# A change to a kernel

A Trainium2 kernel in raw Bass for eight cores. Each change is traced through the code before it is run; then its result is given, and at the end why.

## The inputs

From the reference program:

~~~python
kernel_name = 'mk_recurrent_d1_jaxref_2048_fd1d37'
def setup_inputs(seed: int = 0):
    np.random.seed(seed)
    _w = jnp.asarray
    def _L0_attn_setup():
        import jax, jax.numpy as jnp
        import numpy as np
        N_EMBD = 2048
        N_Q_HEAD = 16
        N_KV_HEADS = 4
        HEAD_SIZE = N_EMBD // N_Q_HEAD
        GROUP = N_Q_HEAD // N_KV_HEADS
        ROPE_BASE = 10000.0
        def apply_rope(x, seq_offset=0):
            B, H, T, D = x.shape
            half = D // 2
            inv_freq = 1.0 / ROPE_BASE ** (jnp.arange(0, half, dtype=jnp.float32) / half)
            pos = jnp.arange(seq_offset, seq_offset + T, dtype=jnp.float32)
            ang = pos[:, None] * inv_freq[None, :]
            cos = jnp.cos(ang)[None, None].astype(x.dtype)
            sin = jnp.sin(ang)[None, None].astype(x.dtype)
            x1, x2 = (x[..., :half], x[..., half:])
            return jnp.concatenate([x1 * cos - x2 * sin, x2 * cos + x1 * sin], axis=-1)
        key = jax.random.key(seed)
        k0, k1, k2, k3, k4 = jax.random.split(key, 5)
        B, T = (4, 2048)
        s = 1.0 / np.sqrt(N_EMBD)
        x = jax.random.normal(k0, (B, T, N_EMBD), dtype=jnp.float32)
        Wq = jax.random.normal(k1, (N_Q_HEAD * HEAD_SIZE, N_EMBD), dtype=jnp.float32) * s
        Wk = jax.random.normal(k2, (N_KV_HEADS * HEAD_SIZE, N_EMBD), dtype=jnp.float32) * s
        Wv = jax.random.normal(k3, (N_KV_HEADS * HEAD_SIZE, N_EMBD), dtype=jnp.float32) * s
        Wp = jax.random.normal(k4, (N_EMBD, N_Q_HEAD * HEAD_SIZE), dtype=jnp.float32) * s
        return {'x': x, 'Wq': Wq, 'Wk': Wk, 'Wv': Wv, 'Wp': Wp}
    _L0_attn_in = _L0_attn_setup()
    def _L0_ffn_setup():
        import jax, jax.numpy as jnp
        import numpy as np
        ZERO_POINT = 128.0
        def _dequant(wq, scale):
            return (wq.astype(jnp.float32) - ZERO_POINT) * scale[:, None]
        key = jax.random.key(seed)
        ks = jax.random.split(key, 7)
        H, I = (2048, 8192)
        B, S = (2, 2048)
        hidden_state = jax.random.normal(ks[0], (B, S, H), dtype=jnp.float32)
        gate_w = jax.random.randint(ks[1], (I, H), 0, 256, dtype=jnp.int32)
        up_w = jax.random.randint(ks[2], (I, H), 0, 256, dtype=jnp.int32)
        down_w = jax.random.randint(ks[3], (H, I), 0, 256, dtype=jnp.int32)
        gate_scale = jax.random.uniform(ks[4], (I,), dtype=jnp.float32) * 0.02
        up_scale = jax.random.uniform(ks[5], (I,), dtype=jnp.float32) * 0.02
        down_scale = jax.random.uniform(ks[6], (H,), dtype=jnp.float32) * 0.02
        return {'hidden_state': hidden_state, 'gate_w': gate_w, 'gate_scale': gate_scale, 'up_w': up_w, 'up_scale': up_scale, 'down_w': down_w, 'down_scale': down_scale}
    _L0_ffn_in = _L0_ffn_setup()
    _d = {
        "L0_attn_x": _L0_attn_in["x"],
        "L0_attn_Wq": _L0_attn_in["Wq"],
        "L0_attn_Wk": _L0_attn_in["Wk"],
        "L0_attn_Wv": _L0_attn_in["Wv"],
        "L0_attn_Wp": _L0_attn_in["Wp"],
        "L0_ffn_gate_w": _L0_ffn_in["gate_w"],
        "L0_ffn_gate_scale": _L0_ffn_in["gate_scale"],
        "L0_ffn_up_w": _L0_ffn_in["up_w"],
        "L0_ffn_up_scale": _L0_ffn_in["up_scale"],
        "L0_ffn_down_w": _L0_ffn_in["down_w"],
        "L0_ffn_down_scale": _L0_ffn_in["down_scale"],
    }
    _x0 = _d["L0_attn_x"]
    _d["L0_attn_x"] = jax.random.normal(jax.random.fold_in(jax.random.key(seed), 1), (8, 2048, 2048), dtype=_x0.dtype)
    del _x0
    return _d
~~~

## The kernel

This version passes the check below. Parts that the changes do not touch are left out, as marked.

~~~python
import numpy as np
from contextlib import ExitStack
import concourse.bass as bass
import concourse.mybir as mybir
from concourse.bass_utils import run_bass_kernel_spmd
from concourse.alu_op_type import AluOpType as OP
F32 = mybir.dt.float32
BF16 = mybir.dt.bfloat16
I32 = mybir.dt.int32
AF = mybir.ActivationFunctionType
AX = mybir.AxisListType.X
T = 2048
CD = 2048
FI = 8192
NT = 16
NCC = 16
NIC = 64
NU = 256
NP = NU // 2
SC = float(1.0 / np.sqrt(128.0))
KB = 1024
SEM_NAMES = (
    ["cst", "msk", "tab", "a_st", "a_mv", "a_sd", "a_rc", "a_mb", "a_xn", "a_tp", "a_ev",
     "kv_mm", "rp", "v_ev", "q_mm", "wv_ld", "prep", "t_sum", "kt_ld", "v_ld",
     "p1", "p2", "p3", "p4", "p5", "p6", "p7", "w_sub", "w_sum",
     "s1", "s5", "r", "q", "c22", "c12", "c21", "ga", "hh",
     "s_mm", "pv_mm", "mx", "nmin", "ex", "lsum", "rcl", "nrm", "y_ev",
     "h_t", "c_mm", "c_ev", "d_mm", "d_sub", "d_sum",
     "d_y1", "d_xa", "d_x1", "d_z1", "d_y2", "d_x2", "d_z2", "d_y3",
     "e_g", "e_sg", "e_o0", "e_o1"]
    + [f"xld{r}" for r in range(4)] + [f"wk_ld{r}" for r in range(4)]
    + [f"cos_ld{r}" for r in range(4)] + [f"q_st{r}" for r in range(4)]
    + [f"k_st{r}" for r in range(4)] + [f"v_st{r}" for r in range(4)]
    + [f"wq_ld{r}" for r in range(2)] + [f"w_ld{r}" for r in range(2)]
    + [f"qp_ld{r}" for r in range(2)] + [f"y_st{r}" for r in range(2)]
    + [f"yc_ld{r}" for r in range(4)]
    + [f"tr{r}" for r in range(4)] + [f"h_st{r}" for r in range(8)]
    + [f"wp_ld{r}" for r in range(8)] + [f"s_st{r}" for r in range(4)]
    + [f"tb_ld{r}" for r in range(11)] + [f"wd_ld{r}" for r in range(3)]
    + [f"xs_ld{r}" for r in range(6)] + [f"o_st{r}" for r in range(4)]
)
TORD = list(range(16)) * 3 + [7, 15, 14, 13, 12, 11, 10, 9, 8, 6, 5, 4, 3, 2, 1, 0]
def unit(u):
    g, tt, h4 = u // 64, TORD[u // 4], u % 4
    return g, tt, h4, 128 * (tt + 1)
def chunks(u):
    s = unit(u)[3]
    return [(0, s)] if s <= 1024 else [(0, 1024), (1024, s)]
CH0 = [0]
TWO0 = [0]
for _u in range(NU):
    CH0.append(CH0[-1] + len(chunks(_u)))
    TWO0.append(TWO0[-1] + (len(chunks(_u)) == 2))
NS = 128
F16 = mybir.dt.float16
YORD = [3, 2, 1, 0]
CJOBS = ([(cb, jc) for cb in range(4) for jc in YORD[0:2]]
         + [(cb, jc) for jc in YORD[2:4] for cb in range(4)]
         + [(cb, jc) for cq in range(1, 4) for jc in YORD for cb in range(4 * cq, 4 * cq + 4)])
CBANK = [5, 7, 6, 0, 1, 2, 3, 4]
def y_last(jc):
    return max(p for p in range(NP) if unit(2 * p)[1] // 4 == jc)
def step(n):
    return n // 4, n // 2, n % 2, n % 4 >= 2
def early(n):
    return [] if n in (32, 64, 96) else [2 * n]
def late(n):
    return [2 * n, 2 * n + 1] if n in (32, 64, 96) else [2 * n + 1]
def h_place(i):
    return ((0, 0), (1, 1), (0, 1), (1, 0))[i]
ND = 64
HBLK = {"T2": 0, "B11": 1, "T1": 2, "T3": 3, "B21": 4, "B22": 5, "T4": 6}
HSLOT = {"B11": 0, "B22": 1, "B21": 3, "T1": 0, "T3": 2, "T2": 1, "T4": 3}
NTB = 11
def dstep(d):
    return d // 32, (d // 8) % 4, d % 8
PARTS = {d: [] for d in range(ND + 1)}
for _i, _qs in enumerate([[0], [1, 2], [3], [4, 5], [6], [7], [], [], [8, 9], [10], [11, 12],
                          [13, 14], [15]]):
    PARTS[25 + _i] += [(0, _q) for _q in _qs]
for _i, _qs in enumerate([[0, 1], [2, 3], [4, 5], [6], [7, 8], [9, 10], [11, 12],
                          [13, 14, 15]]):
    PARTS[57 + _i] += [(1, _q) for _q in _qs]
def buf(half, q):
    if half == 0:
        return q % 2, q // 2 + 1
    return q % 6, q // 6 + 1 + (8 if q % 6 < 2 else 0)
def build_program():
    nc = bass.Bass("TRN2", target_bir_lowering=False)
    es = ExitStack()
    S = {n: es.enter_context(nc.semaphore(n)) for n in SEM_NAMES}
    def din(name, shape, dt):
        return nc.dram_tensor(name, shape, dt, kind="ExternalInput").ap()
    x_d = din("x", [T, CD], F32)
    xT_d = din("xT", [CD, T], F32)
    wk_d = din("wk", [4, 128, 2048], F32)
    wv_d = din("wv", [128, 8192], F32)
    wq_d = din("wq", [16, 128, 2048], F32)
    wp_d = din("wp", [16, 128, 2048], F32)
    gw_d = din("gw", [32, 128, 4096], I32)
    uw_d = din("uw", [32, 128, 4096], I32)
    dw_d = din("dw", [32, 128, 4096], I32)
    gs_d = din("gs", [128, 64], F32)
    us_d = din("us", [128, 64], F32)
    ds_d = din("ds", [128, 16], F32)
    cos_d = din("cost", [128, T], F32)
    sin_d = din("sint", [128, T], F32)
    idn_d = din("idn", [128, 128], BF16)
    idh_d = din("idh", [128, 128], F16)
    msk_d = din("msk", [128, 128], BF16)
    out_d = nc.dram_tensor("out", [CD, T], F32, kind="ExternalOutput").ap()
    h_scr = nc.dram_tensor("h_scr", [2, 4, 7, 128, 4096], BF16, kind="Internal").ap()
    s_scr = nc.dram_tensor("s_scr", [CD, T], BF16, kind="Internal").ap()
    k_scr = nc.dram_tensor("k_scr", [4, 128, T], BF16, kind="Internal").ap()
    v_scr = nc.dram_tensor("v_scr", [4, 128, NT, 128], BF16, kind="Internal").ap()
    q_scr = nc.dram_tensor("q_scr", [4, 128, NT, 4, 128], BF16, kind="Internal").ap()
    y_scr = nc.dram_tensor("y_scr", [4, 16, 128, 512], BF16, kind="Internal").ap()
    def small(name, cols, dt=F32):
        return es.enter_context(nc.sbuf_tensor(name, [128, cols], dt))
# ... lines 120 to 137 left out
    def at(name, kb, cols, dt):
        with ExitStack() as tmp:
            if kb:
                tmp.enter_context(nc.sbuf_tensor(f"pad_{name}", [128, int(kb * KB)],
                                                 mybir.dt.uint8))
            return tmp.enter_context(nc.sbuf_tensor(name, [128, cols], dt))
    def bank(name, b, n, dt=F32):
        with ExitStack() as tmp:
            if b:
                tmp.enter_context(nc.psum_tensor(f"pad_{name}", [128, 512 * b], F32))
            return tmp.enter_context(
                nc.psum_tensor(name, [128, (512 if dt == F32 else 1024) * n], dt))
    XC = [at(f"XC{c}", 16 * c, 8192, F16) for c in range(4)]
# ... lines 151 to 161 left out
    def halves(c):
        return XC[c][:, 0:4096], XC[c][:, 4096:8192]
    TB = [{f"T{i}": at(f"T{i}_{h}", 64 + 32 * h + 8 * (i - 1), 4096, F16)[:]
           for i in range(1, 5)} for h in range(2)]
# ... lines 166 to 170 left out
    E = [at(f"E{r}", 128 + 4 * r, T, BF16) for r in range(2)]
    PT = at("PT", 136, 16 * 256, BF16)
    ga = [at(f"ga{r}", 144 + 2 * r, 512, F32) for r in range(8)]
    KT = at("KT", 176, T, BF16)
    V = at("V", 180, NT * 128, BF16)
# ... lines 176 to 185 left out
    YC = [at(f"YC{c}", (64, 80, 32, 96)[YORD.index(c)], 8192, BF16) for c in range(4)]
    TR = [at(f"TR{r}", (0, 8, 16, 24, 48, 56, 112, 120, 196, 32, 40)[r], 4096, BF16)
          for r in range(NTB)]
    wd = [at(f"wd{r}", (128, 176, 160)[r], 4096, F16) for r in range(3)]
    wz = [at(f"wz{r}", (136, 168)[r], 4096, F16) for r in range(2)]
    acc = [at(f"acc{r}", 64 + 4 * r if r < 12 else 144 + 4 * (r - 12), 1024, F32)
           for r in range(16)]
    sv = [at(f"sv{r}", (184, 186, 12, 20, 28, 52)[r], 1024, BF16) for r in range(6)]
    xs = [at(f"xs{r}", (188, 192, 8, 16, 24, 48)[r], 1024, F32) for r in range(6)]
    tp = [bank(f"tp{r}", 2 * r, 2, F16) for r in range(2)]
    jb = [bank(f"jb{r}", 4 + r, 1) for r in range(4)]
    sc = [bank(f"sc{r}", 2 * r, 2) for r in range(2)]
    o_ps = bank("o_ps", 4, 1)
    X_ps = bank("X_ps", 5, 1)
    Y_ps = bank("Y_ps", 6, 1)
    Z_ps = bank("Z_ps", 7, 1)
    c_ps = [bank(f"c_ps{r}", r, 1) for r in range(8)]
    DY = [bank(f"DY{r}", (5, 0)[r], 1) for r in range(2)]
    DX = [bank(f"DX{r}", (7, 1)[r], 1) for r in range(2)]
    DZ = [bank(f"DZ{r}", (6, 2)[r], 1) for r in range(2)]
    def xcol(cc, t0, n):
        return XC[t0 // 512][:, cc * 512 + t0 % 512:cc * 512 + t0 % 512 + n]
    def y_col(hd, jc):
        return YC[jc][:, hd * 512:hd * 512 + 512]
    def sync_program(e):
        for tt in range(NT):
            if tt >= 4:
                e.wait_ge(S["a_xn"], tt - 3)
            if tt == 8:
                e.wait_ge(S["wv_ld"], 64)
            e.dma_start(xr[tt % 4][:], x_d[tt * 128:(tt + 1) * 128, :]
                        ).then_inc(S[f"xld{tt % 4}"], 16)
        for q in range(64):
            h, jc = q // 4, q % 4
            e.wait_ge(S["rp"], 4 * (16 + q + 1))
            e.dma_start(q_scr[h // 4, :, 4 * jc:4 * jc + 4, h % 4, :],
                        qst[jc][:].rearrange("p (a t) -> p a t", a=4)
                        ).then_inc(S[f"q_st{jc}"], 16)
            if q == 15:
                for r in range(4):
                    e.wait_ge(S[f"k_st{r}"], 64)
                    e.wait_ge(S[f"v_st{r}"], 64)
                e.wait_ge(S["a_xn"], NT)
                load_kt(e, 0)
                load_v(e, 0)
        load_qp(e, 0)
        for n in range(NS):
            if n % 2 == 0 and n // 2 + 1 < 64:
                load_qp(e, n // 2 + 1)
            if n >= 1:
                if n >= 2 and late(n - 1)[0] != 2 * n - 1:
                    transpose_p(e, 2 * n - 2)
                transpose_p(e, 2 * n - 1)
            if n in (32, 64, 96):
                load_kt(e, n // 32)
            if n >= 2:
                store_y(e, n - 2)
            if n >= 1 and step(n - 1)[3]:
                for blk in ("B11", "B22", "B21"):
                    store_h(e, n - 1, blk)
            if n >= 5 and n % 4 in (1, 2):
                for blk in ("T1", "T3", "T2", "T4"):
                    store_h(e, n - 3, blk)
# ... lines 249 to 266 left out
        for r in range(8):
            e.wait_ge(S[f"h_st{r}"], 16 * (32 if r % 4 == 2 else 64))
        e.wait_ge(S["c_mm"], 16)
        for b in range(9):
# ... lines 271 to 277 left out
    def load_tb(e, b):
        ph = b // 7
        e.dma_start(TR[b % NTB][:], h_scr[ph // 4, ph % 4, b % 7]
                    ).then_inc(S[f"tb_ld{b % NTB}"], 16)
    def load_qp(e, b):
        g, tt = b // 16, TORD[b]
        if b >= 2:
            e.wait_ge(S["s_mm"], CH0[4 * (b - 1)])
        if b == 0:
            for r in range(4):
                e.wait_ge(S[f"q_st{r}"], 16 * 16)
        e.dma_start(qp[b % 2][:].rearrange("p (h t) -> p h t", h=4), q_scr[g, :, tt, :, :]
                    ).then_inc(S[f"qp_ld{b % 2}"], 16)
    def load_kt(e, g):
        if g:
            e.wait_ge(S["s_mm"], CH0[64 * g])
        e.dma_start(KT[:], k_scr[g]).then_inc(S["kt_ld"], 16)
    def load_v(e, g):
        if g:
            e.wait_ge(S["pv_mm"], 32 * g)
        e.dma_start(V[:], v_scr[g].rearrange("p b d -> p (b d)")).then_inc(S["v_ld"], 16)
    def transpose_p(e, u):
        g, tt, h4, s = unit(u)
        p = u // 2
        e.wait_ge(S["nrm"], u + 1)
        if p >= 1:
            e.wait_ge(S["pv_mm"], p)
        e.dma_start_transpose(
            PT[:].rearrange("p (b c) -> p b c", b=16)[
                :, 0:tt + 1, (u % 2) * 128:(u % 2) * 128 + 128],
            E[u % 2][:, 0:s]).then_inc(S[f"tr{u % 4}"], 16)
    def store_y(e, p):
        g, tt, h4, s = unit(2 * p)
        e.wait_ge(S["y_ev"], p + 1)
        e.dma_start(y_scr[tt // 4, 4 * g + h4:4 * g + h4 + 2, :,
                          (tt % 4) * 128:(tt % 4) * 128 + 128].rearrange("h p t -> p h t"),
                    ys[p % 2][:].rearrange("p (h t) -> p h t", h=2)
                    ).then_inc(S[f"y_st{p % 2}"], 16)
    def load_yc(e, jc):
        e.wait_ge(S["y_st0"], 16 * (y_last(jc) // 2 + 1))
        e.wait_ge(S["y_st1"], 16 * (y_last(jc) // 2 + 1))
        e.dma_start(YC[jc][:].rearrange("p (h t) -> p h t", h=16),
                    y_scr[jc].rearrange("h p t -> p h t")
                    ).then_inc(S[f"yc_ld{jc}"], 16)
    def store_h(e, n, blk):
        k2, mt, half, up = step(n)
        b, i = 2 * k2 + half, HSLOT[blk]
        if blk[0] == "B":
            e.wait_ge(S["hh"], 4 * b + i + 1)
        else:
            e.wait_ge(S["h_t"], 4 * b + ("T1", "T3", "T2", "T4").index(blk) + 1)
        kk = k2 % 8
        e.dma_start(h_scr[half, k2 // 8, HBLK[blk], :, kk * 512:kk * 512 + 512],
                    hs[4 * half + i][:]).then_inc(S[f"h_st{4 * half + i}"], 16)
    def gpsimd_program(e):
        for j in range(4):
            t = (1, 2, 3, 3)[j]
            e.wait_ge(S[f"xld{t}"], 16)
            e.dma_start(wk[j][:], wk_d[j]).then_inc(S[f"wk_ld{j}"], 16)
        for j in range(4):
            e.wait_ge(S[f"wk_ld{j}"], 16)
            e.dma_start(wv[:, j * 2048:(j + 1) * 2048], wv_d[:, j * 2048:(j + 1) * 2048]
                        ).then_inc(S["wv_ld"], 16)
        e.wait_ge(S["xld3"], 48)
        load_wq(e, 0)
        load_wq(e, 1)
        for h in range(2, 16):
            load_wq(e, h)
            if h == 9:
                load_w(e, 0)
        for n in range(NS):
            if n % 2 == 0 and n // 2 + 1 < 64:
                if n == 0:
                    e.wait_ge(S["q_mm"], 64)
                    e.wait_ge(S["t_sum"], 8)
                else:
                    e.wait_ge(S["p4"], n)
                load_w(e, n // 2 + 1)
            if n == 126:
                e.wait_ge(S["p4"], 126)
                load_wp(e, 0)
                load_wp(e, 1)
            e.wait_ge(S["s5"], n + 1)
            e.wait_ge(S["q"], n + 1)
            e.tensor_tensor(qq[:], qq[:], s5[:], OP.add).then_inc(S["c22"], 1)
            if n == 127:
                load_wp(e, 2)
        load_wp(e, 3)
        e.wait_ge(S["hh"], 4 * 64)
        e.wait_ge(S["c_mm"], 8)
        for cb in range(4, 8):
            load_wp(e, cb)
        e.wait_ge(S["pv_mm"], NP)
        load_wd(e, 0)
        e.wait_ge(S["c_mm"], 16)
        for cb in range(8, 12):
            load_wp(e, cb)
        load_wd(e, 1)
        e.wait_ge(S["c_mm"], 32)
        for cb in range(12, 16):
            load_wp(e, cb)
        e.wait_ge(S["c_mm"], 48)
        load_wd(e, 2)
        for d in range(ND):
            if 1 <= d and d + 2 < ND:
                e.wait_ge(S["d_mm"], 7 * d)
                load_wd(e, d + 2)
            if d == 24:
                load_xs(e, 0, 0)
                load_xs(e, 0, 1)
            if d == 56:
                for q in range(6):
                    load_xs(e, 1, q)
            if d >= 1:
                for part in PARTS[d - 1]:
                    pool_part(e, *part)
        for part in PARTS[ND - 1] + PARTS[ND]:
            pool_part(e, *part)
        for r in range(4):
            e.wait_ge(S[f"o_st{r}"], 16 * 8)
    def pool_part(e, half, q):
        if on_pool(half, q):
            add_x(e, half, q)
        q += 6 if half else 2
        if q < 16:
            load_xs(e, half, q)
    def load_wd(e, d):
        e.dma_start(wd[d % 3][:], dw_d[d % 32]).then_inc(S[f"wd_ld{d % 3}"], 16)
    def part_done(e, g):
        e.wait_ge(S[f"e_o{g % 2}"], g // 2 + 1)
    def load_xs(e, half, q):
        r = buf(half, q)[0]
        if half == 0 and q >= 2:
            part_done(e, q - 2)
        elif half == 0:
            for i in range(4):
                e.wait_ge(S[f"s_st{i}"], 16 * 16)
        elif q < 6:
            part_done(e, 14)
            part_done(e, 15)
            e.wait_ge(S["d_mm"], 7 * 56)
        else:
            part_done(e, 16 + q - 6)
        e.dma_start(xs[r][:], xT_d[q * 128:(q + 1) * 128, half * 1024:(half + 1) * 1024]
                    ).then_inc(S[f"xs_ld{r}"], 16)
        e.dma_start(sv[r][:], s_scr[q * 128:(q + 1) * 128, half * 1024:(half + 1) * 1024]
                    ).then_inc(S[f"xs_ld{r}"], 16)
    def on_pool(half, q):
        return half == 1 and q % 2 == 1
    def add_x(e, half, q):
        g = 16 * half + q
        e.wait_ge(S["e_sg"], g + 1)
        e.tensor_tensor(acc[q][:], acc[q][:], xs[buf(half, q)[0]][:], OP.add
                        ).then_inc(S[f"e_o{g % 2}"], 1)
    def load_wq(e, h):
        if h >= 2:
            e.wait_ge(S["q_mm"], 4 * (h - 1))
        e.dma_start(wq[h % 2][:], wq_d[h]).then_inc(S[f"wq_ld{h % 2}"], 16)
    def load_wp(e, cb):
        e.dma_start(wp[cb % 8][:], wp_d[cb]).then_inc(S[f"wp_ld{cb % 8}"], 16)
    def load_w(e, mt):
        e.dma_start(raw[mt % 2][:], (uw_d if mt % 2 else gw_d)[mt // 2]
                    ).then_inc(S[f"w_ld{mt % 2}"], 16)
    def t_sum(e, i, dst, x, y):
        if i > 1:
            e.wait_ge(S["t_sum"], i - 1)
        e.tensor_tensor(dst, x, y, OP.subtract).then_inc(S["t_sum"], 1)
    def t_sums(e, i):
        a = TB[i // 5]
        if i % 4 == 1:
            t_sum(e, i, a["T1"], a["B12"], a["B11"])
            t_sum(e, i + 1, a["T2"], a["B22"], a["T1"])
        else:
            t_sum(e, i, a["T3"], a["B22"], a["B12"])
            t_sum(e, i + 1, a["T4"], a["B21"], a["T2"])
    def ln_head(e, tt):
        e.wait_ge(S[f"xld{tt % 4}"], 16 * (tt // 4 + 1))
        if tt >= 2:
            e.wait_ge(S["a_mv"], tt - 1)
        for q in range(4):
            e.bn_stats(st[tt % 2][:, 6 * q:6 * q + 6],
                       xr[tt % 4][:, 512 * q:512 * q + 512]).then_inc(S["a_st"], 1)
        e.wait_ge(S["a_st"], 4 * tt + 4)
        if tt >= 4:
            e.wait_ge(S["a_sd"], tt - 3)
            e.wait_ge(S["a_mb"], tt - 3)
        e.bn_aggr(mv[tt % 4][:], st[tt % 2][:]).then_inc(S["a_mv"], 1)
    def ln_tail(e, tt):
        e.wait_ge(S["a_sd"], tt + 1)
        if tt >= 4:
            e.wait_ge(S["a_xn"], tt - 3)
        e.reciprocal(rc[tt % 4][:], sd[tt % 4][:]).then_inc(S["a_rc"], 1)
        e.wait_ge(S["a_rc"], tt + 1)
        e.scalar_tensor_tensor(mb[tt % 4][:], mv[tt % 4][:, 0:1], -1.0, rc[tt % 4][:],
                               OP.mult, OP.mult).then_inc(S["a_mb"], 1)
    def rope(e, i, ps, jc, dst, scale):
# ... lines 474 to 476 left out
        if i >= 2:
            e.wait_ge(S["rp"], 4 * (i - 1))
        e.scalar_tensor_tensor(a[:], ps[:], scale, cos_b[:, c0:c1], OP.mult, OP.mult
                               ).then_inc(S["rp"], 1)
        e.scalar_tensor_tensor(b[0:64, :], ps[64:128, :], scale, sin_b[64:128, c0:c1],
                               OP.mult, OP.mult).then_inc(S["rp"], 1)
        e.scalar_tensor_tensor(b[64:128, :], ps[0:64, :], scale, sin_b[0:64, c0:c1],
                               OP.mult, OP.mult).then_inc(S["rp"], 1)
        e.wait_ge(S["rp"], 4 * i + 3)
        e.tensor_tensor(dst, a[:], b[:], OP.add).then_inc(S["rp"], 1)
    def w_sub(e, mt):
        e.wait_ge(S[f"w_ld{mt % 2}"], 16 * (mt // 2 + 1))
        e.tensor_scalar(raw[mt % 2][:], raw[mt % 2][:], -128.0, None, OP.add
                        ).then_inc(S["w_sub"], 1)
    def w_sums(e, mt, first):
# ... lines 492 to 495 left out
        if first:
# ... lines 497 to 500 left out
            e.tensor_tensor(z2, z1, a11, OP.subtract).then_inc(S["w_sum"], 1)
        else:
            e.tensor_tensor(z3, a11, a21, OP.subtract).then_inc(S["w_sum"], 1)
            e.wait_ge(S["w_sum"], 4 * mt + 2)
            e.tensor_tensor(z4, a12, z2, OP.subtract).then_inc(S["w_sum"], 1)
    def row_max(e, u):
        ch = chunks(u)
        if u >= 4:
            e.wait_ge(S["ex"], CH0[u - 3])
        for i, (a, b) in enumerate(ch):
            e.wait_ge(S["s_mm"], CH0[u] + i + 1)
            dst = nm[u % 4][:] if len(ch) == 1 else nm2[u % 4][:, i:i + 1]
            e.tensor_reduce(dst, sc[(CH0[u] + i) % 2][:, 0:b - a], AX, OP.max,
                            negate=True).then_inc(S["mx"], 1)
# ... lines 515 to 518 left out
    def normalise(e, u):
        ch, s = chunks(u), unit(u)[3]
        e.wait_ge(S["ex"], CH0[u + 1])
        if len(ch) == 2:
# ... lines 523 to 525 left out
            e.reciprocal(rl[u % 4][:], ls[u % 4][:]).then_inc(S["rcl"], 1)
        else:
            e.reciprocal(rl[u % 4][:], ls2[u % 4][:, 0:1]).then_inc(S["rcl"], 1)
        e.wait_ge(S["rcl"], u + 1)
        e.tensor_scalar(E[u % 2][:, 0:s], E[u % 2][:, 0:s], rl[u % 4][:], None,
                        OP.mult).then_inc(S["nrm"], 1)
    def h_part(e, n, i, src):
        k2, mt, half, up = step(n)
        b, k = 2 * k2 + half, 2 * k2 + h_place(i)[0]
        e.wait_ge(S["ga"], 4 * b + i + 1)
        if k2 >= 1:
            e.wait_ge(S[f"h_st{4 * half + i}"], 16 * k2 * (1 if i == 2 else 2))
        e.scalar_tensor_tensor(hs[4 * half + i][:], src[:], us_c[:, k:k + 1], ga[4 * half + i][:],
                               OP.mult, OP.mult).then_inc(S["hh"], 1)
    def h_diff(e, n, i):
        k2, mt, half, up = step(n)
        b = 2 * k2 + half
        b11, b22, b12, b21 = (hs[4 * half + j] for j in range(4))
        x, y, dst, st = ((b12, b11, b11, 0), (b22, b12, b12, None), (b22, b11, b22, 1),
                         (b21, b22, b21, 3))[i]
        e.wait_ge(S["hh"], 4 * b + 4)
        if i:
            e.wait_ge(S["h_t"], 4 * b + i)
        if st is not None:
            e.wait_ge(S[f"h_st{4 * half + st}"], 16 * (2 * k2 + 1))
        e.tensor_tensor(dst[:], x[:], y[:], OP.subtract).then_inc(S["h_t"], 1)
    def piece_read(e, n, i):
        k2, mt, half, up = step(n)
        e.wait_ge(S["hh" if up else "ga"], 4 * (2 * k2 + half) + i + 1)
    def vector_program(e):
        e.memset(zp_c[:], -128.0).then_inc(S["prep"], 1)
        e.memset(eps_c[:], 1e-5).then_inc(S["prep"], 1)
        for tt in range(5):
            ln_head(e, tt)
            ln_tail(e, tt)
        for c in range(4):
            for hk in range(4):
                tt = 4 * c + 5 + hk
                if tt < NT:
                    ln_head(e, tt)
                e.wait_ge(S["kv_mm"], 8 * c + hk + 1)
                if c >= 1:
                    e.wait_ge(S[f"k_st{hk}"], 16 * c)
# ... lines 569 to 571 left out
        for q in range(64):
            e.wait_ge(S["q_mm"], q + 1)
            if q >= 4:
                e.wait_ge(S[f"q_st{q % 4}"], 16 * (q // 4))
            else:
                e.wait_ge(S[f"k_st{q}"], 64)
            rope(e, 16 + q, jb[q % 4], q % 4, qst[q % 4][:], SC)
# ... lines 579 to 590 left out
        for n in range(NS):
            k2, mt, half, up = step(n)
            more = mt + 1 < 64
            diffs = n >= 4 and n % 4 < 2
            e.wait_ge(S["p6"], n + 1)
            e.wait_ge(S["s1"], n + 1)
# ... lines 597 to 614 left out
            if up:
                e.wait_ge(S["p2"], n + 1)
                h_part(e, n, 0, X_ps)
            if half and more:
                w_sums(e, mt + 1, True)
            for u in early(n):
# ... lines 621 to 635 left out
            if more:
                if half:
                    w_sums(e, mt + 1, False)
                else:
                    w_sub(e, mt + 1)
            if n == NS - 1:
# ... lines 642 to 649 left out
        for i in range(4):
            h_diff(e, NS - 1, i)
        for j, (cb, jc) in enumerate(CJOBS):
            e.wait_ge(S["c_mm"], j + 1)
            if j >= 4:
# ... lines 655 to 659 left out
        for d in range(ND):
            half, ph, rp = dstep(d)
            c1, c2 = acc[2 * rp], acc[2 * rp + 1]
            y, x, z = DY[d % 2], DX[d % 2], DZ[d % 2]
            if ph:
                e.wait_ge(S["d_mm"], 7 * d + 1)
                e.wait_ge(S["d_z2"], d - 7)
                e.wait_ge(S["d_y1"], d)
                e.tensor_tensor(c1[:, 512:1024], y[:], c1[:, 512:1024], OP.add
                                ).then_inc(S["d_y1"], 1)
            e.wait_ge(S["d_mm"], 7 * d + 2)
            e.wait_ge(S["d_y1"], d + 1)
            if ph == 0:
                e.wait_ge(S["d_x1"], d + 1)
            e.tensor_tensor(c1[:, 512:1024], x[:], c1[:, 512:1024], OP.add
                            ).then_inc(S["d_xa"], 1)
            if ph:
                e.wait_ge(S["d_y2"], d - 7)
                e.wait_ge(S["d_x1"], d)
                e.wait_ge(S["d_y3"], d - 7)
                e.tensor_tensor(c2[:].rearrange("p (b t) -> p b t", b=2),
                                x[:, None, :].to_broadcast([128, 2, 512]),
                                c2[:].rearrange("p (b t) -> p b t", b=2), OP.add
                                ).then_inc(S["d_x1"], 1)
            e.wait_ge(S["d_mm"], 7 * d + 3)
            e.wait_ge(S["d_x1"], d + 1)
            e.tensor_tensor(c2[:, 512:1024], z[:], c2[:, 512:1024], OP.add
                            ).then_inc(S["d_z1"], 1)
            e.wait_ge(S["d_mm"], 7 * d + 4)
            e.wait_ge(S["d_z1"], d + 1)
            e.tensor_tensor(c2[:, 512:1024], y[:], c2[:, 512:1024], OP.add
                            ).then_inc(S["d_y2"], 1)
            if d + 1 < ND:
                d_sums(e, d + 1, True)
            if ph:
                e.wait_ge(S["d_mm"], 7 * d + 5)
                e.wait_ge(S["d_x2"], d)
                e.tensor_tensor(c1[:, 0:512], x[:], c1[:, 0:512], OP.add
                                ).then_inc(S["d_x2"], 1)
            if d + 1 < ND:
                d_sums(e, d + 1, False)
            e.wait_ge(S["d_mm"], 7 * d + 6)
            e.wait_ge(S["d_xa"], d + 1)
            e.tensor_tensor(c1[:, 512:1024], z[:], c1[:, 512:1024], OP.add
                            ).then_inc(S["d_z2"], 1)
            e.wait_ge(S["d_mm"], 7 * d + 7)
            e.wait_ge(S["d_x1"], d + 1)
            e.tensor_tensor(c2[:, 0:512], y[:], c2[:, 0:512], OP.add
                            ).then_inc(S["d_y3"], 1)
            for part in PARTS[d]:
                combine(e, *part)
        for part in PARTS[ND]:
            combine(e, *part)
    def d_sums(e, d, first):
        w, z = wd[d % 3], wz[d % 2]
        a11, a12, a21, a22 = (w[:, i * 1024:i * 1024 + 1024] for i in range(4))
        z1, z2, z3, z4 = (z[:, i * 1024:i * 1024 + 1024] for i in range(4))
        e.wait_ge(S["d_sub"], d + 1)
        if first:
            if d >= 2:
                e.wait_ge(S["d_mm"], 7 * (d - 2) + 6)
            elif d == 1:
                e.wait_ge(S["c_mm"], 64)
            e.tensor_tensor(z1, a21, a22, OP.add).then_inc(S["d_sum"], 1)
            e.wait_ge(S["d_sum"], 4 * d + 1)
            e.tensor_tensor(z2, z1, a11, OP.subtract).then_inc(S["d_sum"], 1)
        else:
            e.tensor_tensor(z3, a11, a21, OP.subtract).then_inc(S["d_sum"], 1)
            e.wait_ge(S["d_sum"], 4 * d + 2)
            e.tensor_tensor(z4, a12, z2, OP.subtract).then_inc(S["d_sum"], 1)
    def combine(e, half, q):
        g = 16 * half + q
        e.wait_ge(S["e_g"], g + 1)
        r, n = buf(half, q)
        e.wait_ge(S[f"xs_ld{r}"], 32 * n)
        e.tensor_tensor(acc[q][:], acc[q][:], sv[r][:], OP.mult
                        ).then_inc(S["e_sg"], 1)
        if not on_pool(half, q):
            add_x(e, half, q)
    def ln_sqrt(e, tt):
        e.wait_ge(S["a_mv"], tt + 1)
        if tt >= 4:
            e.wait_ge(S["a_rc"], tt - 3)
        e.activation(sd[tt % 4][:], mv[tt % 4][:, 1:2], AF.Sqrt, bias=eps_c[:], scale=1.0
                     ).then_inc(S["a_sd"], 1)
    def ln_apply(e, tt):
        e.wait_ge(S["a_mb"], tt + 1)
        if tt >= 2:
            e.wait_ge(S["a_tp"], tt - 1)
        e.activation(xnb[tt % 2][:], xr[tt % 4][:], AF.Identity, bias=mb[tt % 4][:],
                     scale=rc[tt % 4][:]).then_inc(S["a_xn"], 1)
    def xnT_evict(e, tt):
        e.wait_ge(S["a_tp"], tt + 1)
        e.activation(XC[tt // 4][:].rearrange("p (c t) -> p c t", c=NCC)[
                         :, :, (tt % 4) * 128:(tt % 4 + 1) * 128],
                     tp[tt % 2][:].rearrange("p (c t) -> p c t", c=NCC),
                     AF.Identity).then_inc(S["a_ev"], 1)
    def v_evict(e, tt):
        c, i = tt // 4, tt % 4
        e.wait_ge(S["kv_mm"], 8 * c + 4 + i + 1)
        if c >= 1:
            e.wait_ge(S[f"v_st{i}"], 16 * c)
        e.activation(vst[i][:], jb[i][:], AF.Identity).then_inc(S["v_ev"], 1)
    def kv_store(e, c, i):
        e.wait_ge(S["rp"], 4 * (4 * c + i + 1))
        e.dma_start(k_scr[i, :, c * 512:c * 512 + 512], qst[i][:]
                    ).then_inc(S[f"k_st{i}"], 16)
        e.wait_ge(S["v_ev"], 4 * c + i + 1)
        e.dma_start(v_scr[:, :, 4 * c + i, :].rearrange("g p d -> p g d"),
                    vst[i][:].rearrange("p (g d) -> p g d", g=4)
                    ).then_inc(S[f"v_st{i}"], 16)
    def cos_load(e, c):
        e.dma_start(cos_b[:, c * 512:c * 512 + 512], cos_d[:, c * 512:c * 512 + 512]
                    ).then_inc(S[f"cos_ld{c}"], 16)
        e.dma_start(sin_b[:, c * 512:c * 512 + 512], sin_d[:, c * 512:c * 512 + 512]
                    ).then_inc(S[f"cos_ld{c}"], 16)
    def y_evict(e, p):
        e.wait_ge(S["pv_mm"], p + 1)
        if p >= 2:
            e.wait_ge(S[f"y_st{p % 2}"], 16 * (p // 2))
        e.activation(ys[p % 2][:], o_ps[:, 0:256], AF.Identity).then_inc(S["y_ev"], 1)
    def exps(e, u):
# ... lines 782 to 786 left out
        if len(ch) == 1:
            e.wait_ge(S["mx"], CH0[u + 1])
        else:
            e.wait_ge(S["nmin"], TWO0[u + 1])
        for i, (a, b) in enumerate(ch):
            e.activation(E[u % 2][:, a:b], sc[(CH0[u] + i) % 2][:, 0:b - a], AF.Exp,
                         bias=nm[u % 4][:], accum_out=ls2[u % 4][:, i:i + 1]
                         ).then_inc(S["ex"], 1)
    def gate_part(e, n, i, src):
        k2, mt, half, up = step(n)
        if k2 >= 1:
            e.wait_ge(S["hh"], 4 * (2 * (k2 - 1) + half) + i + 1)
        k = 2 * k2 + h_place(i)[0]
        e.activation(ga[4 * half + i][:], src[:], AF.Silu, scale=gs_c[:, k:k + 1]
                     ).then_inc(S["ga"], 1)
    def scalar_program(e):
# ... lines 803 to 808 left out
        e.dma_start(msk[:], msk_d).then_inc(S["msk"], 16)
        e.wait_ge(S["prep"], 2)
        for tt in range(4):
            ln_sqrt(e, tt)
# ... lines 813 to 846 left out
        for n in range(NS):
# ... lines 848 to 865 left out
            for u in early(n):
                exps(e, u)
            if not up:
                e.wait_ge(S["p2"], n + 1)
                gate_part(e, n, 0, X_ps)
# ... lines 871 to 874 left out
            if n >= 1:
                y_evict(e, n - 1)
            if not up:
                e.wait_ge(S["c21"], n + 1)
                gate_part(e, n, 3, s1[n % 2])
        exps(e, 2 * NS - 1)
        y_evict(e, NP - 1)
        for j, (cb, jc) in enumerate(CJOBS):
            e.wait_ge(S["c_ev"], j + 1)
            e.dma_start(s_scr[cb * 128:(cb + 1) * 128, jc * 512:(jc + 1) * 512],
                        sst[j % 4][:]).then_inc(S[f"s_st{j % 4}"], 16)
            if j == 48:
                sub_d(e, 0)
        for d in range(ND):
            half, ph, rp = dstep(d)
            c1, c2 = acc[2 * rp], acc[2 * rp + 1]
            y, x = DY[d % 2], DX[d % 2]
            if ph == 0:
                e.wait_ge(S["d_mm"], 7 * d + 1)
                if half:
                    e.wait_ge(S[f"o_st{2 * rp % 4}"], 16 * (2 * rp // 4 + 1))
                e.activation(c1[:, 512:1024], y[:], AF.Identity).then_inc(S["d_y1"], 1)
                e.wait_ge(S["d_mm"], 7 * d + 2)
                if half:
                    e.wait_ge(S[f"o_st{(2 * rp + 1) % 4}"], 16 * ((2 * rp + 1) // 4 + 1))
                e.activation(c2[:].rearrange("p (b t) -> p b t", b=2),
                             x[:, None, :].to_broadcast([128, 2, 512]), AF.Identity
                             ).then_inc(S["d_x1"], 1)
            if d >= 1 and dstep(d - 1)[1] == 3:
                silus(e, d - 1)
            if d + 1 < ND:
                sub_d(e, d + 1)
            if ph == 0:
                e.wait_ge(S["d_mm"], 7 * d + 5)
                e.activation(c1[:, 0:512], x[:], AF.Identity).then_inc(S["d_x2"], 1)
            if d >= 1:
                for part in PARTS[d - 1]:
                    out_store(e, *part)
        silus(e, ND - 1)
        for part in PARTS[ND - 1] + PARTS[ND]:
            out_store(e, *part)
    def sub_d(e, d):
        e.wait_ge(S[f"wd_ld{d % 3}"], 16 * (d // 3 + 1))
        e.activation(wd[d % 3][:], wd[d % 3][:], AF.Identity, bias=zp_c[:], scale=1.0
                     ).then_inc(S["d_sub"], 1)
    def silus(e, d):
        half, ph, rp = dstep(d)
        for i, done in ((0, ("d_x2", "d_z2")), (1, ("d_y2", "d_y3"))):
            q = 2 * rp + i
            for sem in done:
                e.wait_ge(S[sem], d + 1)
            e.activation(acc[q][:], acc[q][:], AF.Silu, scale=ds_c[:, q:q + 1]
                         ).then_inc(S["e_g"], 1)
    def out_store(e, half, q):
        g = 16 * half + q
        part_done(e, g)
        if g >= 4:
            e.wait_ge(S[f"o_st{g % 4}"], 16 * (g // 4))
        e.dma_start(out_d[q * 128:(q + 1) * 128, half * 1024:(half + 1) * 1024], acc[q][:]
                    ).then_inc(S[f"o_st{g % 4}"], 16)
    def x_transposes(e, tt):
        e.wait_ge(S["a_xn"], tt + 1)
        if tt >= 2:
            e.wait_ge(S["a_ev"], tt - 1)
        for cc in range(NCC):
            i = e.transpose(tp[tt % 2][:, cc * 128:(cc + 1) * 128],
                            xnb[tt % 2][:, cc * 128:(cc + 1) * 128], idh[:])
        i.then_inc(S["a_tp"], 1)
    def rows_job(e, dst, w, jc, done):
        for cc in range(NCC):
            i = e.matmul(dst[:], w[:, cc * 128:(cc + 1) * 128], xcol(cc, jc * 512, 512),
                         start=(cc == 0), stop=(cc == NCC - 1))
        i.then_inc(done, 1)
    def k_job(e, c, hk):
        if hk == 0:
            e.wait_ge(S["a_ev"], 4 * c + 4)
        if c == 0:
            e.wait_ge(S[f"wk_ld{hk}"], 16)
        else:
            e.wait_ge(S["v_ev"], 4 * (c - 1) + hk + 1)
        rows_job(e, jb[hk], wk[hk], c, S["kv_mm"])
    def v_job(e, c, i):
        tt = 4 * c + i
        if tt == 0:
            e.wait_ge(S["wv_ld"], 64)
        e.wait_ge(S["rp"], 4 * tt + 3)
        for cc in range(NCC):
            m = e.matmul(jb[i][:], xcol(cc, tt * 128, 128), wv[:, cc * 512:(cc + 1) * 512],
                         start=(cc == 0), stop=(cc == NCC - 1))
        m.then_inc(S["kv_mm"], 1)
    def product(e, ps, w, blk, x, first, done):
        for cc in range(8):
            i = e.matmul(ps[:], w[:, blk * 1024 + cc * 128:blk * 1024 + cc * 128 + 128],
                         x[:, cc * 512:cc * 512 + 512],
                         start=(first and cc == 0), stop=(cc == 7), skip_group_check=True)
        i.then_inc(done, 1)
    def scores(e, u):
        g, tt, h4, s = unit(u)
        if u % 64 == 0:
            e.wait_ge(S["kt_ld"], 16 * (g + 1))
        if u % 4 == 0:
            e.wait_ge(S[f"qp_ld{(u // 4) % 2}"], 16 * (u // 8 + 1))
        q = qp[(u // 4) % 2][:, h4 * 128:h4 * 128 + 128]
        for i, (a, b) in enumerate(chunks(u)):
            n = CH0[u] + i
            if n >= 2:
                e.wait_ge(S["ex"], n - 1)
            for c0 in range(a, b, 512):
                c1 = min(c0 + 512, b)
                m = e.matmul(sc[n % 2][:, c0 - a:c1 - a], q,
                             KT[:, c0:c1], start=True, stop=(c1 < s))
            if b == s:
                m = e.matmul(sc[n % 2][:, s - 128 - a:s - a], idn[:], msk[:],
                             start=False, stop=True)
            m.then_inc(S["s_mm"], 1)
    def pv(e, p):
        g, tt, h4, s = unit(2 * p)
        if p % 32 == 0:
            e.wait_ge(S["v_ld"], 16 * (g + 1))
        for r in (0, 1):
            u = 2 * p + r
# ... lines 996 to 1003 left out
    def proj_job(e, j):
# ... lines 1005 to 1016 left out
        elif j <= 6:
            e.wait_ge(S["ex"], CH0[NU])
        else:
            e.wait_ge(S["y_ev"], NP)
        for hd in range(NCC):
# ... lines 1022 to 1024 left out
    def down_product(e, d, ps, w, blk, h, first):
        tb = 7 * (d // 8) + HBLK[h]
        if d % 8 == 0:
            e.wait_ge(S[f"tb_ld{tb % NTB}"], 16 * (tb // NTB + 1))
        for kk in range(8):
            i = e.matmul(ps[:], w[:, blk * 1024 + kk * 128:blk * 1024 + kk * 128 + 128],
                         TR[tb % NTB][:, kk * 512:kk * 512 + 512],
                         start=(first and kk == 0), stop=(kk == 7), skip_group_check=True)
        i.then_inc(S["d_mm"], 1)
    def bank_free(e, d, sem, b):
        if d >= 2:
            e.wait_ge(S[sem], d - 1)
        else:
            e.wait_ge(S["c_ev"], 57 + 3 * d + b)
    def tensor_program(e):
        e.wait_ge(S["cst"], 16)
        for tt in range(4):
            x_transposes(e, tt)
        for c in range(4):
            for hk in range(4):
                k_job(e, c, hk)
                if c < 3 and hk in (0, 2):
                    x_transposes(e, 4 * c + 4 + hk // 2)
            for i in range(4):
                v_job(e, c, i)
                if c < 3 and i in (0, 2):
                    x_transposes(e, 4 * c + 6 + i // 2)
        for q in range(64):
# ... lines 1053 to 1055 left out
            if q < 4:
                e.wait_ge(S["v_ev"], 12 + q + 1)
            else:
                e.wait_ge(S["rp"], 4 * (16 + q - 4) + 3)
            rows_job(e, jb[q % 4], wq[h % 2], jc, S["q_mm"])
        e.wait_ge(S["rp"], 4 * 80)
        e.wait_ge(S["msk"], 32)
        for n in range(NS):
            k2, mt, half, up = step(n)
            w, z, x = raw[mt % 2], ws[mt % 2], TB[half]
            if n == 0:
                e.wait_ge(S["t_sum"], 8)
            e.wait_ge(S["w_sub"], mt + 1)
            if n >= 1:
# ... lines 1070 to 1092 left out
        for j in range(64):
            if j == 3:
                pv(e, NP - 1)
            proj_job(e, j)
        for d in range(ND):
            w, z = wd[d % 3], wz[d % 2]
            y, x, zp = DY[d % 2], DX[d % 2], DZ[d % 2]
# ... lines 1100 to 1119 left out
        def _(e):
            sync_program(e)
        @block.gpsimd
        def _(e):
            gpsimd_program(e)
        @block.vector
        def _(e):
            vector_program(e)
        @block.scalar
        def _(e):
            scalar_program(e)
        @block.tensor
        def _(e):
            tensor_program(e)
    es.close()
    return nc
def _consts():
    import ml_dtypes
# ... lines 1138 to 1144 left out
    msk = np.where(jj > ii, -1e30, 0.0).astype(ml_dtypes.bfloat16)
    return (np.ascontiguousarray(cos.astype(np.float32)),
            np.ascontiguousarray(sin.astype(np.float32)),
            np.ascontiguousarray(idn), np.ascontiguousarray(idh), np.ascontiguousarray(msk))
def _slabs(w, rows, dt):
    w = np.asarray(w, dt)
    o, i = w.shape
    w = w.reshape(o // rows, rows, i // 128, 128).transpose(0, 3, 2, 1)
    return np.ascontiguousarray(w).reshape(o // rows, 128, (i // 128) * rows)
def _pairs(w):
    w = np.asarray(w, np.int32).reshape(32, 2, 128, 2, 8, 128).transpose(0, 5, 1, 3, 4, 2)
    return np.ascontiguousarray(w).reshape(32, 128, 4096)
def _down(w):
    w = np.asarray(w, np.int32).reshape(8, 2, 128, 4, 8, 2, 128)
    return np.ascontiguousarray(w.transpose(3, 0, 6, 1, 5, 4, 2)).reshape(32, 128, 4096)
_NC_CACHE = [None]
def kernel(L0_attn_x, L0_attn_Wq, L0_attn_Wk, L0_attn_Wv, L0_attn_Wp,
# ... lines 1162 to 1186 left out
    res = run_bass_kernel_spmd(nc, in_maps, core_ids=list(range(8)))
    return np.stack([np.ascontiguousarray(np.asarray(res.results[b]["out"]).T)
                     for b in range(8)], axis=0)
if __name__ == "__main__":
# ... lines 1191 to 1193 left out
~~~

## The check

Each version is built for the chip and then run in the instruction-level simulator with its race detector on. The run must end, and the outputs must be finite and agree with the reference within bounds. A version can fail by a data race, a semaphore race, a deadlock, NaN or inf, wrong values, a read of memory that it has not written, or a refusal by the build. The simulator fills memory that was never written with NaN and refuses most reads of bytes that still belong to an earlier tile.

## Change 1, to the kernel above

~~~diff
--- before.py
+++ after.py
@@ -78,8 +78,8 @@
 for _i, _qs in enumerate([[0], [1, 2], [3], [4, 5], [6], [7], [], [], [8, 9], [10], [11, 12],
                           [13, 14], [15]]):
     PARTS[25 + _i] += [(0, _q) for _q in _qs]
-for _i, _qs in enumerate([[0, 1], [2, 3], [4, 5], [6], [7, 8], [9, 10], [11, 12],
-                          [13, 14, 15]]):
+for _i, _qs in enumerate([[0, 1], [2, 3], [4, 5], [6], [7, 8], [9, 10], [11, 12, 13],
+                          [14, 15]]):
     PARTS[57 + _i] += [(1, _q) for _q in _qs]
 def buf(half, q):
     if half == 0:
@@ -211,8 +211,8 @@
         for tt in range(NT):
             if tt >= 4:
                 e.wait_ge(S["a_xn"], tt - 3)
-            if tt == 8:
-                e.wait_ge(S["wv_ld"], 64)
+            if 4 <= tt < 8:
+                e.wait_ge(S["wv_ld"], 16 * (tt - 3))
             e.dma_start(xr[tt % 4][:], x_d[tt * 128:(tt + 1) * 128, :]
                         ).then_inc(S[f"xld{tt % 4}"], 16)
         for q in range(64):
@@ -691,6 +691,9 @@
                             ).then_inc(S["d_y2"], 1)
             if d + 1 < ND:
                 d_sums(e, d + 1, True)
+            else:
+                for part in PARTS[d]:
+                    combine(e, *part)
             if ph:
                 e.wait_ge(S["d_mm"], 7 * d + 5)
                 e.wait_ge(S["d_x2"], d)
@@ -706,8 +709,9 @@
             e.wait_ge(S["d_x1"], d + 1)
             e.tensor_tensor(c2[:, 0:512], y[:], c2[:, 0:512], OP.add
                             ).then_inc(S["d_y3"], 1)
-            for part in PARTS[d]:
-                combine(e, *part)
+            if d + 1 < ND:
+                for part in PARTS[d]:
+                    combine(e, *part)
         for part in PARTS[ND]:
             combine(e, *part)
     def d_sums(e, d, first):
@@ -910,8 +914,10 @@
             if d >= 1:
                 for part in PARTS[d - 1]:
                     out_store(e, *part)
+        for part in PARTS[ND - 1]:
+            out_store(e, *part)
         silus(e, ND - 1)
-        for part in PARTS[ND - 1] + PARTS[ND]:
+        for part in PARTS[ND]:
             out_store(e, *part)
     def sub_d(e, d):
         e.wait_ge(S[f"wd_ld{d % 3}"], 16 * (d // 3 + 1))
~~~

### Trace

1. The diff, hunk by hunk.
   - Hunk 1: part `(1, 13)` moves from `PARTS[64]` to `PARTS[63]`. `PARTS[63]` is now q = 11, 12, 13 and `PARTS[64]` is q = 14, 15. Touches `acc`, `xs`, `sv`, and semaphores `e_g`, `e_sg`, `e_o*`, `o_st*`, `xs_ld*`.
   - Hunk 2: in `sync_program`, the single wait `wv_ld >= 64` before x load 8 becomes four waits, 16, 32, 48, 64, before loads 4 to 7. Touches `wv_ld`, `xld*`, `xr`.
   - Hunk 3: on the Vector queue at d = 63, the combines of `PARTS[63]` run after the `d_y2` addition.
   - Hunk 4: the end-of-loop `combine` is skipped at d = 63.
   - Hunk 5: on the Scalar queue, the stores of `PARTS[63]` come before `silus(e, 63)`.

2. Hunk 1: does q = 13 have its gate by d = 63? `silus(d)` handles q = 2·rp and 2·rp + 1, and d = 62 has rp = 6, so it produces q = 12 and 13. Scalar calls `silus(e, d - 1)` when `dstep(d - 1)[1] == 3`, so `silus(62)` runs in iteration 63. After it, `e_g` is 16 + 14 = 30. `combine(1, 13)` has g = 29 and waits for `e_g >= 30`, which matches exactly.

3. Operands of q = 11, 12, 13. `buf(1, 11)` gives (5, 2), `buf(1, 12)` gives (0, 11) and `buf(1, 13)` gives (1, 11).
   - Slot 0 receives 8 fills in half 0, then q = 0, 6, 12 of half 1. The eleventh fill is q = 12, so the wait is 352. Slot 1 likewise.
   - Pool loads q = 13 in `pool_part(1, 7)`, which is in `PARTS[61]` and runs in Pool iteration 62. Its wait is `part_done(23)`. That needs only the combine of q = 7 and Pool's own `add_x`.
   - The data therefore does not depend on the moved combines.

4. Hunks 3 and 4: can the Vector queue block for ever at d = 63?
   - The combines wait for `e_g` 28, 29 and 30. `silus(62)` waits for `d_x2`, `d_z2`, `d_y2`, `d_y3 >= 63`, all increments of d = 62 or earlier, which Vector has already issued.
   - Scalar reaches it in iteration 63 without any d = 63 value, because ph = 3 skips both activation blocks.
   - Scalar's preceding work is `out_store` of `PARTS[61]`, in iteration 62. That needs Vector combines of d = 61 and Pool adds in Pool iteration 62.
   No cycle appears.

5. Memory of the moved combines. At d = 63, rp = 7, so the remaining additions touch `acc[14]` and `acc[15]`. The combines touch `acc[11]`, `acc[12]`, `acc[13]`, finished at d = 61 and d = 62 and gated by `e_g`. `acc[11]` is at 64 + 44 = 108 KiB; `acc[12..15]` are at 144, 148, 152, 156 KiB. No byte is shared. The d = 63 banks stay occupied longer, but no d = 64 writes them. The branch executes each part once: the `else` covers d = 63, and the guarded tail covers the others.

6. Hunk 5: does storing before `silus(63)` deadlock?
   - `out_store` for g = 27, 28, 29 waits for `e_o1 >= 14`, `e_o0 >= 15`, `e_o1 >= 15`.
   - Even q is added by Vector, directly after its multiply. Odd q is added by Pool: after its loop it runs q = 11, 12, 13 in order, needing `e_sg` 28 and 30.
   - Vector's combines at d = 63 precede anything that needs `silus(63)`, so Scalar gets past the stores.
   - `o_st3` for g = 27 must reach 96, and six earlier stores (3, 7, 11, 15, 19, 23) give 96.
   - Then `silus(63)` waits for `d_z2` and `d_y3 >= 64`, issued by Vector after the combines. The parts of q = 14 and 15 follow.
   The order is consistent.

7. Hunk 2: can the new waits deadlock? Pool issues `wk` loads after `xld1`, `xld2`, `xld3` reach 16, and loads 1 to 3 are issued with no wait. The `wv` loads need only `wk_ld*`. Pool's later `wait_ge(S["xld3"], 48)` comes after all four `wv` issues, so x load 4 waiting on `wv_ld` is satisfiable. At tt = 7 the value is 64, so load 8 still follows the whole of `wv`.

8. Hunk 2: which increments meet 16, 32 and 48? The Pool lines are `e.wait_ge(S[f"wk_ld{j}"], 16)` followed by `e.dma_start(wv[:, j * 2048:...` with `.then_inc(S["wv_ld"], 16)`.
   - Between the issue of wv DMA 0 and DMA 1 there is only a wait on `wk_ld1`. The `wk` loads were all issued earlier, so `wk_ld1` can be 16 already. Nothing waits on `wv_ld` between the four.
   - All four DMAs can therefore be in flight on one semaphore, each adding up to sixteen +1 increments from independent engines.
   - The Trainium skill states that with two DMAs in flight on a shared semaphore, a wait for the first 16 can pass on a mixture of both DMAs' increments, and that one queue does not order completions.
   - So `wv_ld >= 16` at tt = 4 can be met by part of DMA 0 plus part of DMA 1, or by DMA 1 ahead of DMA 0. The same holds for 32 and 48. Only 64, the full total, has a unique meaning.

9. Does another line order these DMAs? The x loads after each wait do not gate Pool: its pending `wv` issues need only `wk_ld*`. The `a_xn` waits in Sync concern `xr`. `v_job` waits for the full 64, so the weights themselves are read correctly. The intermediate waits guard no `wv` bytes here, yet they remain waits that different increments can meet.

10. Contrast with the other shared counters. `xs_ld` pairs two DMAs but is always waited at 32·n, with refills gated by `part_done`. `o_st` and `h_st` have a wait before the next increment of the same semaphore. Before the change, `wv_ld` was waited only at its total, 64, in Sync and in `v_job`. The three partial thresholds are new, and no printed line closes them.

11. Weighing. The tail reordering in hunks 1, 3, 4 and 5 holds in counts, memory and progress. The values should also be correct, since `wv` is consumed only at 64. What remains is the partial waits on `wv_ld` over four unordered DMAs. The race detector is expected to meet these near the start, at x load 4, before any later phase. Parts of `sync_program` and `scalar_program` are left out, but the deciding lines are printed. The forecast is a semaphore race.

Verdict before the run: it fails with a semaphore race (chance of passing: 7 in 100).

### Result

The version failed with a semaphore race.

~~~text
SemaphoreRace: SP (I-51) waits for semaphore $115 wv_ld >= 16, which can be met by Pool (I-2406) (incremented it to 16) and also by Pool (I-2412) (incremented it to 64): on hardware the wait may pass after either.
~~~

## Trying a fix

Step 8 found it: Sync's `wv_ld >= 16` guards x load 4, while Pool's I-2406 and I-2412, the first and fourth `wv` DMAs, are unordered. Pool must wait for earlier counts before each next issue; this keeps all four staggered Sync waits.

~~~diff
--- before.py
+++ after.py
@@ -337,4 +337,6 @@
         for j in range(4):
             e.wait_ge(S[f"wk_ld{j}"], 16)
+            if j:
+                e.wait_ge(S["wv_ld"], 16 * j)
             e.dma_start(wv[:, j * 2048:(j + 1) * 2048], wv_d[:, j * 2048:(j + 1) * 2048]
                         ).then_inc(S["wv_ld"], 16)
~~~

Each later `wv` DMA is issued only after the counts of the earlier ones, so 16, 32 and 48 each have one meaning. Pool's new waits need only its own DMAs, and `xld3 >= 48` still follows all four, so no cycle forms. The race came near the start and could hide a fault in the moved tail, but its counts and memory agree on recount, which leaves a small risk. Chance of passing: 92 in 100.

The patched version passed the check.

The pass confirms that Pool's waits remove the reported race and that the new waits complete; the patched version was not run on a chip. The patch cures the fault and keeps the four staggered SP waits. It gives up overlap among the `wv` loads. One semaphore per load would keep that overlap. The moved tail passed only together with the rest and was not tested alone.

## Why change 1 failed

The deciding rule is on the Trainium skill's DMA page: completions are not FIFO, and a partial count on a semaphore shared by DMAs in flight does not say which load landed. Before the change, SP and `v_job` waited only for 64, the full total of the four loads, so no partial count was ever used.

On a chip the early pass can occur, but the code shows no damaged data. `v_job` at tt 0 still waits for 64, `xr` reuse is held by `a_xn`, and the original let loads 4 to 7 run without any `wv_ld` wait. Only pacing changes; that chip behaviour was not run.

The trace in hindsight. The forecast was right, and step 8, which decided it, holds. Step 11 also named x load 4 as the place. One detail in step 4 is loose: it has Vector issue all the increments that `silus(62)` waits for, but the `d_x2` increments of the steps with `ph == 0` are Scalar's own, issued earlier on its queue, so its conclusion is unchanged. Step 9's remark that the partial waits guard no `wv` bytes also stands. Steps 8 and 9 rest on printed lines; the progress claims of steps 4 and 6 also lean on the Tensor queue's loop over d, which is partly left out. The first result did not judge the reordered tail of steps 2 to 6. The patched version keeps that tail and passed, which agrees with those steps.

To carry over. When one wait on a DMA semaphore's final total is split into waits on partial totals, check for each partial total that every increment it does not count is ordered either after that wait or after the increments that it counts; otherwise give the loads that must be told apart their own semaphores.
